# A change to a kernel

A Trainium2 kernel in Tile for eight cores. Each change is traced through the code before it is run; then its result is given, and at the end why.

## The inputs

From the reference program:

~~~python
kernel_name = 'mk_conv_preact_d2_conv_nchw256_r4_8675ad'
~~~

The reference program's inputs, by name, type and shape, before any split over the cores:

~~~text
x: bfloat16 [32, 64, 56, 56]
L0_conv_weight: bfloat16 [64, 64, 3, 3]
L0_conv_scale: bfloat16 [64]
L1_conv_v_reduce: bfloat16 [16, 64]
L1_conv_g_reduce: bfloat16 [16]
L1_conv_b_reduce: bfloat16 [16]
L1_conv_bn_gamma: bfloat16 [16]
L1_conv_bn_beta: bfloat16 [16]
L1_conv_bn_mean: bfloat16 [16]
L1_conv_bn_var: bfloat16 [16]
L1_conv_v_span: bfloat16 [784, 16]
L1_conv_g_span: bfloat16 [784]
L1_conv_b_span: bfloat16 [784]
~~~

## The kernel

This version passes the check below.

~~~python
import contextlib
import numpy as np
import ml_dtypes
from concourse import bass, mybir
from concourse.libnrt import PhysicalAddress, logical_to_physical_core_id, get_dma_mask_from_physical
BF = mybir.dt.bfloat16
F32 = mybir.dt.float32
AF = mybir.ActivationFunctionType
OP = mybir.AluOpType
E = mybir.EngineType
NP = 119
NQ = 117
NPC = 19
CHUNKS = [(0, 0, 2), (0, 2, 3), (0, 5, 3), (1, 0, 3), (1, 3, 3), (1, 6, 2)]
SENDS = [(0, 0, 1), (0, 1, 2), (0, 3, 2), (0, 5, 1), (0, 6, 2), (1, 0, 2), (1, 2, 1), (1, 3, 1)] + [(1, r, 1) for r in range(4, 8)]
NSB = 4
MAXR = 3
EPS = 1e-5
def input_shard_spec():
    return {"x": (("core_a", "core_b", "hbm"), None, None, None)}
def kernel(tc, ins, outs):
    nc = tc.nc
    out = outs[0]
    x = ins["x"]
    ident_d = nc.inline_tensor(np.eye(128, dtype=np.float32).astype(ml_dtypes.bfloat16), name="c_ident")
    pa = np.zeros((128, 128), np.float32)
    pb = np.zeros((128, 128), np.float32)
    for i in range(128):
        for j in range(128):
            if i // 2 == j // 2:
                pa[i, j] = 0.5
            if (i % 64) // 2 == (j % 64) // 2:
                pb[i, j] = 0.25
    pair_d = nc.inline_tensor(np.concatenate([pa, pb], axis=1), name="c_pair")
    e17 = np.zeros((17, NP), np.float32)
    mk = np.zeros((NP, 7), np.float32)
    for f in range(7):
        for j in range(17):
            e17[j, f * 17 + j] = 1.0
            mk[f * 17 + j, 6 - f] = 1.0
    e17_d = nc.inline_tensor(e17, name="c_e17")
    mk_d = nc.inline_tensor(mk, name="c_mask")
    Wp = nc.dram_tensor("wp_tab", [11, 16, 19 * 17], BF)
    Xd = [nc.dram_tensor(f"xpatch{P}", [3, 1241, 128], BF) for P in range(2)]
    recv = [nc.dram_tensor(f"recv{k}", [7, 128, 392 * n], BF) for k, (P, r0, n) in enumerate(SENDS[:-NSB])]
    with contextlib.ExitStack() as st:
        cpool = st.enter_context(tc.tile_pool(name="const", bufs=1))
        xpool = st.enter_context(tc.tile_pool(name="xp", bufs=1))
        wk = st.enter_context(tc.tile_pool(name="wk", bufs=2))
        xtp = st.enter_context(tc.tile_pool(name="xt", bufs=2))
        up = st.enter_context(tc.tile_pool(name="u", bufs=3))
        ps8 = st.enter_context(tc.psum_pool(name="ps8", bufs=1))
        rot = [0, 0]
        def banks2():
            j = (rot[0] + 1) // 2 % 3
            rot[0] = 2 * ((rot[0] + 1) // 2) + 2
            return ps8.tile([128, 2, 512], F32, name=f"pair{j}", offset=4096 * j)
        def bank_of6(dt=F32):
            j = rot[0] % 6
            rot[0] += 1
            return ps8.tile([128, 2048 // mybir.dt.size(dt)], dt, name=f"one{j}_{mybir.dt.size(dt)}", offset=2048 * j)
        def bank_small(dt=F32):
            j = 6 + rot[1] % 2
            rot[1] += 1
            return ps8.tile([128, 2048 // mybir.dt.size(dt)], dt, name=f"small{j}_{mybir.dt.size(dt)}", offset=2048 * j)
        opool = st.enter_context(tc.tile_pool(name="ov", bufs=1))
        xin = [opool.tile([128, 56, 56], BF, name=f"xin{P}", offset=6272 * P) for P in range(2)]
        def load_x(P, engs):
            for h in range(2):
                engs[h].dma_start(out=xin[P][:, 28 * h:28 * h + 28, :].rearrange("p h w -> p (h w)"),
                                  in_=x[2 * P:2 * P + 2, :, 28 * h:28 * h + 28, :].rearrange("b c h w -> (b c) (h w)"))
        load_x(0, (nc.sync, nc.scalar))
        cw = cpool.tile([64, 64, 9], BF, name="cw")
        nc.scalar.dma_start(out=cw[:], in_=ins["L0_conv_weight"][:].rearrange("o i kh kw -> o i (kh kw)"))
        pair = cpool.tile([128, 256], F32, name="pair")
        nc.gpsimd.dma_start(out=pair[:, :128], in_=pair_d[:, :128])
        ident = cpool.tile([128, 128], BF, name="ident")
        nc.gpsimd.dma_start(out=ident[:], in_=ident_d[:])
        csc = cpool.tile([64, 1], BF, name="csc")
        nc.scalar.dma_start(out=csc[:], in_=ins["L0_conv_scale"][:].rearrange("(p o) -> p o", o=1))
        epst = cpool.tile([128, 2], F32, name="epst")
        nc.vector.memset(epst[:, 0:1], EPS)
        nc.scalar.activation(out=epst[:, 1:2], in_=epst[:, 0:1], func=AF.Sqrt)
        vs = cpool.tile([49, 16, 16], BF, name="vs")
        nc.sync.dma_start(out=vs[:], in_=ins["L1_conv_v_span"][:].rearrange("(k g) j -> k g j", g=16))
        gs = cpool.tile([49, 16], BF, name="gs")
        nc.sync.dma_start(out=gs[:], in_=ins["L1_conv_g_span"][:].rearrange("(k g) -> k g", g=16))
        bs = cpool.tile([49, 16], BF, name="bs")
        nc.sync.dma_start(out=bs[:], in_=ins["L1_conv_b_span"][:].rearrange("(k g) -> k g", g=16))
        vr = cpool.tile([16, 64], BF, name="vr")
        nc.sync.dma_start(out=vr[:], in_=ins["L1_conv_v_reduce"][:])
        load_x(1, (nc.sync, nc.sync))
        sm = cpool.tile([16, 6], BF, name="sm")
        for i, n in enumerate(("g_reduce", "b_reduce", "bn_gamma", "bn_beta", "bn_mean", "bn_var")):
            nc.sync.dma_start(out=sm[:, i:i + 1], in_=ins["L1_conv_" + n][:].rearrange("(p o) -> p o", o=1))
        e17t = cpool.tile([17, NP], F32, name="e17t")
        nc.sync.dma_start(out=e17t[:], in_=e17_d[:])
        mask = cpool.tile([NP, 7], F32, name="mask")
        nc.sync.dma_start(out=mask[:], in_=mk_d[:])
        nc.sync.dma_start(out=pair[:, 128:], in_=pair_d[:, 128:])
        xs = [[opool.tile([128, 30, 58], BF, name=f"xs{P}{h}", offset=12544 + 3488 * (2 * P + h)) for h in range(2)] for P in range(2)]
        x1f = [xpool.tile([128, 3600], BF, name=f"x1n{P}") for P in range(2)]
        x1n = [t[:, :3360].rearrange("p (h w) -> p h w", w=60) for t in x1f]
        x1 = [xpool.tile([128, 56, 56], BF, name=f"x1_{P}") for P in range(2)]
        zt = cpool.tile([128, 384], BF, name="zt")
        nc.vector.memset(zt[:], 0.0)
        wrows = Wp[:].rearrange("k g f -> (k g) f")
        for (r0, r1) in ((0, 88), (88, 176)):
            nc.gpsimd.dma_start(out=wrows[r0:r1], in_=zt[:r1 - r0, :323])
        for P in range(2):
            for h in range(2):
                nc.gpsimd.memset(xs[P][h][:, 29 * h:29 * h + 1, :], 0.0)
                nc.gpsimd.memset(xs[P][h][:, :, 0:58:57], 0.0)
        for P in range(2):
            nc.gpsimd.memset(x1n[P][:, :, 56:60], 0.0)
            nc.gpsimd.memset(x1f[P][:, 3360:], 0.0)
        zv = zt[:].rearrange("p (w c) -> p w c", w=3)
        for P in range(2):
            nc.gpsimd.dma_start(out=Xd[P][:, 0:61, :].rearrange("w r c -> r w c"), in_=zv[:61])
            nc.gpsimd.dma_start(out=Xd[P][:, 1181:1241, :].rearrange("w r c -> r w c"), in_=zv[:60])
        sgw = cpool.tile([64, 9, 64], BF, name="sgw")
        dsc = cpool.tile([64, 64], BF, name="dsc")
        wc = cpool.tile([128, 9, 64], BF, name="wc")
        def conv_weights_a():
            nc.scalar.activation(out=sgw[:], in_=cw[:].rearrange("o i k -> o k i"), func=AF.Sign)
        def scale_diag():
            nc.vector.tensor_tensor(out=dsc[:], in0=ident[:64, :64], in1=csc[:, 0:1].to_broadcast([64, 64]), op=OP.mult)
        def conv_weights_b():
            ptw = banks2()
            for k in range(9):
                for h in range(2):
                    nc.tensor.matmul(ptw[64 * h:64 * h + 64, k // 8, (k % 8) * 64:(k % 8) * 64 + 64], lhsT=sgw[:, k, :], rhs=dsc[:],
                                     start=True, stop=True, skip_group_check=True)
            pf = ptw[:].rearrange("p a b -> p (a b)")
            for (k0, k1) in ((0, 3), (3, 9)):
                nc.vector.tensor_copy(out=wc[:, k0:k1].rearrange("p k o -> p (k o)"), in_=pf[:, 64 * k0:64 * k1])
        R = {}
        load = [0.0, 0.0]
        def warm(n):
            pw = bank_small()
            for _ in range(n):
                nc.tensor.matmul(pw[:, :384], lhsT=zt[:, :128], rhs=zt[:, :384], start=True, stop=True)
        sums = [cpool.tile([128, 2], F32, name=f"sums{P}") for P in range(2)]
        negm = [cpool.tile([128, 1], F32, name=f"negm{P}") for P in range(2)]
        def mean(P):
            for h in range(2):
                nc.vector.tensor_scalar(out=x1[P][:, 28 * h:28 * h + 28, :], in0=xin[P][:, 28 * h:28 * h + 28, :], scalar1=1.0, scalar2=0.0,
                                        op0=OP.mult, op1=OP.add, accum_out=sums[P][:, h:h + 1])
        def mean_pair(P):
            pm = bank_small()
            for h in range(2):
                if P == 0 and h == 1:
                    warm(2)
                nc.tensor.matmul(pm[:, :1], lhsT=pair[:, 0:128], rhs=sums[P][:, h:h + 1], start=(h == 0), stop=(h == 1))
            nc.vector.tensor_scalar(out=negm[P][:], in0=pm[:, :1], scalar1=-1.0 / 3136.0, scalar2=None, op0=OP.mult)
        SIGN = [(0, 1, 16, 0), (0, 16, 30, 15), (1, 0, 29, 27)]
        def sign(P, i):
            h, o0, o1, r0 = SIGN[i]
            nc.scalar.activation(out=xs[P][h][:, o0:o1, 1:57], in_=xin[P][:, r0:r0 + o1 - o0, :], func=AF.Sign,
                                 bias=negm[P][:, :1], scale=1.0)
        stats = {}
        def conv(P, c):
            if c == 0:
                stats[P] = wk.tile([128, 2, 4, 6], F32, name="stats")
            h, l0 = c // 2, 14 * (c % 2)
            pc = [bank_small() if (P, c) == (1, 3) else bank_of6() for _ in range(2)]
            for k in range(10):
                for b in range(2):
                    for s_ in range(2):
                        if k < 9:
                            kh, kw = k // 3, k % 3
                            lhsT = wc[64 * b:64 * b + 64, k, :]
                            rhs = xs[P][h][64 * b:64 * b + 64, l0 + 7 * s_ + kh:l0 + 7 * s_ + kh + 7, kw:kw + 56]
                        else:
                            lhsT = ident[64 * b:64 * b + 64, 64 * b:64 * b + 64]
                            rhs = xin[P][64 * b:64 * b + 64, 14 * c + 7 * s_:14 * c + 7 * s_ + 7, :]
                        nc.tensor.matmul(pc[b][64 * s_:64 * s_ + 64, :392], lhsT=lhsT, rhs=rhs, start=(k == 0), stop=(k == 9))
                yield
            def evac(b, copy=nc.scalar.copy):
                for s_ in range(2):
                    copy(out=x1[P][64 * b:64 * b + 64, 14 * c + 7 * s_:14 * c + 7 * s_ + 7, :].rearrange("p h w -> p (h w)"),
                         in_=pc[b][64 * s_:64 * s_ + 64, :392])
            def moments(b):
                nc.vector.bn_stats(out=stats[P][:, b, c, :], in_=pc[b][:, :392])
            if P == 0:
                order = ((moments, 0), (evac, 1), (moments, 1), (evac, 0)) if c == 0 else \
                    ((evac, 0), (evac, 1), (moments, 0), (moments, 1)) if c == 1 else \
                    ((moments, 0), (moments, 1), (evac, 0), (evac, 1))
                for f, b in order[:3]:
                    f(b)
                if c == 3:
                    yield
                order[3][0](order[3][1])
                yield
            elif c == 3:
                evac(0)
                evac(1)
                yield
                moments(0)
                yield
                moments(1)
                load[1] += 940
            else:
                evac(0)
                yield
                evac(1)
                yield
                moments(0)
                moments(1)
        def normalize(P):
            mv = wk.tile([128, 2, 2], F32, name="mv")
            for b in range(2):
                nc.vector.bn_aggr(out=mv[:, b, :], in_=stats[P][:, b].rearrange("p a b -> p (a b)"))
            msq = wk.tile([128, 2], F32, name="msq")
            nc.vector.tensor_tensor(out=msq[:], in0=mv[:, :, 0], in1=mv[:, :, 0], op=OP.mult)
            nc.vector.tensor_tensor(out=mv[:, :, 1], in0=mv[:, :, 1], in1=msq[:], op=OP.add)
            yield
            pm = bank_small()
            nc.tensor.matmul(pm[:, :4], lhsT=pair[:, 128:256], rhs=mv[:].rearrange("p b s -> p (b s)"), start=True, stop=True)
            yield
            g = wk.tile([128, 5], F32, name="g5")
            for b in range(2):
                nc.vector.tensor_copy(out=g[64 * b:64 * b + 64, 0:2], in_=pm[64 * b:64 * b + 64, 2 * b:2 * b + 2])
            nc.vector.scalar_tensor_tensor(out=g[:, 2:3], in0=g[:, 0:1], scalar=g[:, 0:1], in1=g[:, 1:2], op0=OP.mult, op1=OP.subtract)
            yield
            nc.scalar.activation(out=g[:, 2:3], in_=g[:, 2:3], func=AF.Sqrt, scale=-1.0, bias=epst[:, 0:1])
            yield
            nc.vector.reciprocal(out=g[:, 3:4], in_=g[:, 2:3])
            nc.vector.scalar_tensor_tensor(out=g[:, 4:5], in0=g[:, 0:1], scalar=-1.0, in1=g[:, 3:4], op0=OP.mult, op1=OP.mult)
            for (i0, i1) in ((0, 32), (32, 56)):
                (nc.vector if P == 0 else nc.gpsimd).tensor_scalar(out=x1n[P][:, i0:i1, 0:56], in0=x1[P][:, i0:i1, :],
                                                                   scalar1=g[:, 3:4], scalar2=g[:, 4:5], op0=OP.mult, op1=OP.add)
                yield
        def transposes(P, h):
            xts = wk.tile([112, 3, 5, 128], BF, name="xts")
            for b in range(3):
                pt = (bank_of6(BF) if b < 2 or P == 1 else bank_small(BF))[:].rearrange("p (k c) -> p k c", c=128)
                for k in range(5):
                    o = 1680 * h + 3 * k + b
                    nc.tensor.transpose(pt[:, k, :], x1f[P][:, o:o + 15 * 127 + 1:15], ident[:])
                src = pt[:112, :5, :].rearrange("p k c -> p (k c)")
                dst = xts[:, b].rearrange("p k c -> p (k c)")
                if P == 0:
                    yield
                    if b == 1:
                        nc.scalar.copy(out=dst, in_=src)
                    else:
                        nc.vector.tensor_copy(out=dst, in_=src)
                elif load[0] + 580 <= load[1] + 400:
                    nc.scalar.copy(out=dst, in_=src)
                    load[0] += 580
                else:
                    nc.vector.tensor_copy(out=dst, in_=src)
                    load[1] += 400
                if P == 1 and b > 0:
                    yield
            for (p0, p1) in ((0, 72), (72, 112)) if (P, h) == (0, 0) else ((0, 112),):
                nc.sync.dma_start(out=Xd[P][:, 61 + 560 * h + 5 * p0:61 + 560 * h + 5 * p1, :].rearrange("b (p k) c -> p b (k c)", k=5),
                                  in_=xts[p0:p1].rearrange("p b k c -> p b (k c)"))
        def rmaps(P):
            xr = x1n[P].rearrange("p (r f) (a t) -> p f t r a", f=7, t=3)
            r = wk.tile([NP, 2, 456], BF, name="r", bufs=1)
            R[P] = xpool.tile([NP, 7, 2, 3, 152], BF, name=f"R{P}")
            for tt in range(3):
                if P == 0:
                    if tt == 0:
                        pr = [bank_small() for _ in range(2)]
                    o = 152 * tt
                else:
                    pt = banks2()
                    pr = [pt[:, b] for b in range(2)]
                    o = 0
                for f in range(7):
                    for b in range(2):
                        nc.tensor.matmul(pr[b][:, o:o + 152].rearrange("p (r a) -> p r a", a=NPC),
                                         lhsT=WR[64 * b:64 * b + 64, 17 * f:17 * f + 128],
                                         rhs=xr[64 * b:64 * b + 64, f, 2 - tt, :, 0:NPC], start=(f == 0), stop=(f == 6),
                                         skip_group_check=True)
                if P == 1:
                    nc.scalar.activation(out=r[:, :, 152 * tt:152 * tt + 152], in_=pt[:NP, :, :152], func=AF.Relu, bias=stv[:, 1:2], scale=stv[:, 0:1])
                    load[0] += 304
                    yield
            if P == 0:
                yield
                for b in range(2):
                    nc.scalar.activation(out=r[:, b], in_=pr[b][:NP, :456], func=AF.Relu, bias=stv[:, 1:2], scale=stv[:, 0:1])
            yield
            for n in range(7):
                if n == 4:
                    yield
                eng = nc.vector if P == 0 and n < 5 else nc.gpsimd
                eng.tensor_scalar(out=R[P][:, n].rearrange("p b t m -> p (b t m)"), in0=r[:].rearrange("p b m -> p (b m)"),
                                  scalar1=mask[:, n:n + 1], scalar2=None, op0=OP.mult)
        U = {}
        pending = []
        wait = [0]
        def load_xt(k):
            P, r0, nr = CHUNKS[k]
            xt = xtp.tile([NQ, MAXR, NPC, 128], BF, name="xt")
            s = Xd[P][0:1, 0, :]
            for rr in range(nr):
                for p in range(3):
                    srcap = bass.AP(tensor=s.tensor, offset=p * 1241 * 128 + 7 * (r0 + rr) * 20 * 128,
                                    ap=[[20 * 128, 13], [128, 3], [1, NPC * 128]])
                    nc.sync.dma_start(out=xt[39 * p:39 * p + 39, rr].rearrange("p n c -> p (n c)"), in_=srcap)
            return xt
        def cols(tt):
            return NPC if 3 * (NPC - 1) + 2 - tt < 56 else NPC - 1
        def ugen(k, tt, xt, ra, rb):
            nr = rb - ra
            u = up.tile([NP, MAXR * NPC, 128], BF, name="U")
            U[(k, tt, ra)] = u
            wn = cols(tt)
            m = nr * wn * 2
            xv = xt[:, ra:rb, :wn].rearrange("p r n (b c) -> p r (n b) c", b=2)
            uv = u[:, :nr * wn].rearrange("p n (b c) -> p (n b) c", b=2)
            for gp in range(8):
                ps = banks2()
                for gi in range(2):
                    g = 2 * gp + gi
                    nc.tensor.matmul(ps[:, gi, :4 * m].rearrange("p (r n d) -> p r n d", r=nr, d=4), lhsT=T[:, tt, g, :],
                                     rhs=xv[:, :, :, 4 * g:4 * g + 4], start=True, stop=True)
                dst = uv[:, :, 8 * gp:8 * gp + 8].rearrange("p m (g d) -> p g m d", g=2)
                src = ps[:NP, :, :4 * m].rearrange("p g (m d) -> p g m d", d=4)
                ca, cd = 8 * m * 0.833 + 51, 8 * m * 1.04 + 65
                if load[0] + ca <= load[1] + cd:
                    nc.scalar.copy(out=dst, in_=src)
                    load[0] += ca
                else:
                    nc.vector.tensor_copy(out=dst, in_=src)
                    load[1] += cd
                yield
        def reduce(k, tt, ra, rb, delay=0):
            P, r0 = CHUNKS[k][0], CHUNKS[k][1] + ra
            nr = rb - ra
            u = U.pop((k, tt, ra))
            t = 2 - tt
            wn = cols(tt)
            for _ in range(delay):
                yield
            for rr in range(nr):
                ps = bank_small()
                for n in range(wn):
                    nc.tensor.matmul(ps[:, 14 * n:14 * n + 14].rearrange("p (b f) -> p b f", b=2), lhsT=u[:, rr * wn + n, :],
                                     rhs=R[P][:, :, :, tt, (r0 + rr) * NPC + n].rearrange("p f b -> p b f"), start=True, stop=True,
                                     skip_group_check=True)
                    if n == 9:
                        yield
                for b in range(2):
                    src = ps[64 * b:64 * b + 64, :14 * wn].rearrange("p (w b f) -> p b f w", b=2, f=7)[:, b]
                    dst = x1[P][64 * b:64 * b + 64, 7 * (r0 + rr):7 * (r0 + rr) + 7, t:56:3]
                    nc.vector.tensor_tensor(out=dst, in0=src, in1=dst, op=OP.add)
                    load[1] += 133 * 1.04 + 65
                if tt == 2:
                    for j, (Ps, rs, ns) in enumerate(SENDS):
                        if (Ps, rs + ns) == (P, r0 + rr + 1):
                            send(j)
                            pending.append([5, j])
                yield
        def drive(*gens, side=None):
            gens = [g for g in gens if g is not None]
            while gens:
                for g in list(gens):
                    try:
                        next(g)
                    except StopIteration:
                        gens.remove(g)
                if side is not None:
                    next(side, None)
                wait[0] -= 1
                for e in pending:
                    e[0] -= 1
                if pending and pending[0][0] <= 0 and wait[0] <= 0:
                    copy_out(pending.pop(0)[1])
                    wait[0] = 5
        def steps(g, n):
            for _ in range(n):
                next(g, None)
        sq = cpool.tile([16, 64], F32, name="sq")
        ssr = cpool.tile([16, 1], F32, name="ssr")
        sqs = cpool.tile([49, 16, 16], F32, name="sqs")
        ss = cpool.tile([49, 16], F32, name="ss")
        tmp16 = cpool.tile([16, 2], F32, name="tmp16")
        st17 = cpool.tile([17, 2], F32, name="st17")
        mhalf = cpool.tile([16, 1], F32, name="mhalf")
        nc.gpsimd.memset(mhalf[:], -0.5)
        nc.gpsimd.memset(st17[:, 0:1], 0.0)
        nc.gpsimd.memset(st17[:, 1:2], 1.0)
        wrd = cpool.tile([16, 2, 64], BF, name="wrd")
        WR = cpool.tile([128, 230], BF, name="WR")
        nc.gpsimd.memset(WR[:], 0.0)
        stv = cpool.tile([NP, 2], F32, name="stv")
        Wt = cpool.tile([49, 16, 17], BF, name="Wt")
        T = cpool.tile([NQ, 3, 16, 128], BF, name="T")
        nc.gpsimd.memset(T[:, :, :, NP:], 0.0)
        def span_sq():
            nc.vector.tensor_tensor(out=sqs[:], in0=vs[:], in1=vs[:], op=OP.mult)
        def span_sum():
            nc.vector.tensor_reduce(out=ss[:], in_=sqs[:], axis=mybir.AxisListType.X, op=OP.add)
        def span_sqrt():
            nc.scalar.activation(out=ss[:], in_=ss[:], func=AF.Sqrt)
        def weights_b():
            nc.vector.tensor_copy(out=Wt[:, :, 16], in_=bs[:])
            nc.vector.reciprocal(out=ss[:], in_=ss[:])
            nc.vector.tensor_tensor(out=ss[:], in0=ss[:], in1=gs[:], op=OP.mult)
            nc.vector.tensor_tensor(out=Wt[:, :, 0:16], in0=vs[:], in1=ss[:].unsqueeze(2).to_broadcast([49, 16, 16]),
                                    op=OP.mult)
            w0 = Wp[0:1, :, 0:1]
            nc.sync.dma_start(out=bass.AP(tensor=w0.tensor, offset=2 * 16 * 323 + 6 * 17, ap=[[17, 7], [16 * 323, 7], [323, 16], [1, 17]]),
                              in_=Wt[:])
            for qw in range(9):
                a, p = qw // 3, qw % 3
                srcap = bass.AP(tensor=w0.tensor, offset=qw * 16 * 323, ap=[[17, 13], [323, 48], [1, NP]])
                nc.sync.dma_start(out=T[39 * p + a:39 * p + 39:3, :, :, :NP].rearrange("q t g f -> q (t g) f"), in_=srcap)
        def reduce_sq():
            nc.vector.tensor_tensor(out=sq[:], in0=vr[:], in1=vr[:], op=OP.mult)
            nc.vector.tensor_reduce(out=ssr[:], in_=sq[:], axis=mybir.AxisListType.X, op=OP.add)
        def weights_b2():
            nc.gpsimd.tensor_tensor(out=ssr[:], in0=ssr[:], in1=mhalf[:], op=OP.pow)
            nc.gpsimd.tensor_tensor(out=ssr[:], in0=ssr[:], in1=sm[:, 0:1], op=OP.mult)
            for h in range(2):
                nc.gpsimd.tensor_scalar(out=wrd[:, h, :], in0=vr[:], scalar1=ssr[:, :1], scalar2=None, op0=OP.mult)
            nc.gpsimd.tensor_scalar(out=tmp16[:, 0:1], in0=sm[:, 5:6], scalar1=EPS, scalar2=None, op0=OP.add)
            nc.gpsimd.tensor_tensor(out=tmp16[:, 0:1], in0=tmp16[:, 0:1], in1=mhalf[:], op=OP.pow)
            nc.gpsimd.tensor_tensor(out=st17[:16, 0:1], in0=tmp16[:, 0:1], in1=sm[:, 2:3], op=OP.mult)
            nc.gpsimd.tensor_tensor(out=tmp16[:, 1:2], in0=sm[:, 1:2], in1=sm[:, 4:5], op=OP.subtract)
            nc.gpsimd.tensor_tensor(out=tmp16[:, 1:2], in0=tmp16[:, 1:2], in1=st17[:16, 0:1], op=OP.mult)
            nc.gpsimd.tensor_tensor(out=st17[:16, 1:2], in0=tmp16[:, 1:2], in1=sm[:, 3:4], op=OP.add)
        def weights_c():
            pw = bank_small()
            nc.tensor.matmul(pw[:, :16], lhsT=wrd[:].rearrange("j h c -> j (h c)"), rhs=ident[:16, :16], start=True, stop=True)
            nc.vector.tensor_copy(out=WR[:, 102:118], in_=pw[:, :16])
            pst = bank_small()
            nc.tensor.matmul(pst[:NP, :2], lhsT=e17t[:], rhs=st17[:], start=True, stop=True)
            nc.vector.tensor_copy(out=stv[:], in_=pst[:NP, :2])
        ms = tc.manual_schedule(engines={E.PE, E.Activation, E.DVE, E.SP})
        ms.__enter__()
        warm(14)
        mean(0)
        scale_diag()
        conv_weights_a()
        span_sq()
        mean_pair(0)
        span_sum()
        conv_weights_b()
        sign(0, 0)
        sign(0, 1)
        span_sqrt()
        sign(0, 2)
        warm(4)
        cv = {(P, c): conv(P, c) for P in range(2) for c in range(4)}
        weights_b()
        reduce_sq()
        weights_b2()
        steps(cv[0, 0], 11)
        mean(1)
        steps(cv[0, 1], 11)
        steps(cv[0, 2], 10)
        mean_pair(1)
        sign(1, 0)
        steps(cv[0, 2], 1)
        sign(1, 1)
        steps(cv[0, 3], 10)
        steps(cv[1, 0], 10)
        steps(cv[0, 3], 1)
        nm = normalize(0)
        next(nm)
        next(nm)
        next(nm)
        next(nm)
        steps(cv[0, 3], 1)
        steps(cv[1, 0], 2)
        steps(cv[1, 1], 9)
        drive(nm)
        drive(transposes(0, 0))
        weights_c()
        steps(cv[1, 1], 1)
        rot[0] -= 2
        drive(transposes(0, 1))
        xts_ = {0: load_xt(0)}
        steps(cv[1, 0], 1)
        sign(1, 2)
        rm = rmaps(0)
        next(rm)
        xts_[1] = load_xt(1)
        drive(cv[1, 1])
        next(rm)
        steps(cv[1, 2], 10)
        drive(rm)
        drive(cv[1, 2])
        steps(cv[1, 3], 11)
        load[:] = [1500.0, 400.0]
        def side():
            for _ in range(4):
                yield
            for _ in cv[1, 3]:
                yield
                yield
            for _ in range(8):
                yield
            for _ in normalize(1):
                for _ in range(2):
                    yield
            for _ in range(8):
                yield
            for h in range(2):
                yield from transposes(1, h)
            yield from rmaps(1)
        sd = side()
        land = [r_[:] for r_ in recv]
        for i in range(NSB):
            land.append(opool.tile([128, 7, 392], BF, name=f"land{i}", offset=5504 * i)[:].rearrange("p r f -> r p f"))
        with tc.collective(replica_groups=[list(range(8))], shared_outs=land, sems=len(SENDS) + 1) as cc:
            def parts(k):
                return [(0, 128)] if k < len(SENDS) - 1 else [(0, 64), (64, 128)]
            def send(k):
                P, r0, nr = SENDS[k]
                src = x1[P][:, 7 * r0:7 * (r0 + nr), :].rearrange("p h w -> p (h w)")
                for arm in tc.SwitchCoreId([E.Pool, E.SP], n=256):
                    rank = arm.logical % 8
                    base = arm.logical - rank
                    dst_p = logical_to_physical_core_id(base, arm.node_id_4)
                    pa_ = PhysicalAddress.from_phys(dst_p, node_id=arm.node_id_4)
                    if rank == 0:
                        if k == 0:
                            cc.wait_entry_barrier(synchronizes=land)
                        nc.sync.dma_start(out=out[2 * P:2 * P + 2, :, 7 * r0:7 * (r0 + nr), :].rearrange("b c h w -> (b c) (h w)"), in_=src)
                    else:
                        for i, (p0, p1) in enumerate(parts(k)):
                            cc.remote_dma(land[k][rank - 1, p0:p1], src[p0:p1], remote_sem=cc.sems[k + i], pid=pa_.pnc, routing_id=pa_.rid,
                                          dma_engine_mask=get_dma_mask_from_physical(int(arm) % 128, dst_p))
            def copy_out(k):
                P, r0, nr = SENDS[k]
                for arm in tc.SwitchCoreId([E.Pool, E.SP], n=256):
                    rank = arm.logical % 8
                    base = arm.logical - rank
                    if rank == 0:
                        dst_p = logical_to_physical_core_id(base, arm.node_id_4)
                        inc = 0
                        for r in range(1, 8):
                            sp = logical_to_physical_core_id(base + r, arm.node_id_4)
                            inc += bin(get_dma_mask_from_physical(sp, dst_p)).count("1")
                        for i, (p0, p1) in enumerate(parts(k)):
                            cc.wait_inc(cc.sems[k + i], inc, acquire=[land[k][:, p0:p1]])
                            dstap = bass.AP(tensor=out[0:1, 0:1, 0:1, 0:1].tensor, offset=((4 + 2 * P) * 64 + p0) * 3136 + 7 * r0 * 56,
                                            ap=[[3136, p1 - p0], [4 * 64 * 3136, 7], [1, 392 * nr]])
                            nc.sync.dma_start(out=dstap, in_=land[k][:, p0:p1].rearrange("r p f -> p r f"))
            prev = None
            for k in range(len(CHUNKS)):
                if k + 1 < len(CHUNKS) and k + 1 not in xts_:
                    xts_[k + 1] = load_xt(k + 1)
                nr = CHUNKS[k][2]
                units = [(tt, 0, nr) for tt in range(3)]
                if k == len(CHUNKS) - 1:
                    units[2:] = [(2, r, r + 1) for r in range(nr)]
                for (tt, ra, rb) in units:
                    drive(ugen(k, tt, xts_[k], ra, rb), reduce(*prev, delay=2 if rb - ra > 1 else 4) if prev else None, side=sd)
                    prev = (k, tt, ra, rb)
            drive(reduce(*prev))
            for e in pending:
                copy_out(e[1])
        ms.__exit__(None, None, None)
~~~

## The check

Each version is built for the chip and then run in the instruction-level simulator with its race detector on. The run must end, and the outputs must be finite and agree with the reference within bounds. A version can fail by a data race, a semaphore race, a deadlock, NaN or inf, wrong values, a read of memory that it has not written, or a refusal by the build. The simulator fills memory that was never written with NaN and refuses most reads of bytes that still belong to an earlier tile. Tile gives a tile its slot at its first write; tiles of one tag take their slots in the order in which the code first writes them, while other ready work may be reordered; a deadlock over slots is found when the kernel is built.

## Change 1, to the kernel above

~~~diff
--- before.py
+++ after.py
@@ -194,7 +194,7 @@
                 yield
             elif c == 3:
                 evac(0)
-                evac(1)
+                evac(1, nc.vector.tensor_copy)
                 yield
                 moments(0)
                 yield
@@ -203,7 +203,7 @@
             else:
                 evac(0)
                 yield
-                evac(1)
+                evac(1, nc.vector.tensor_copy if c == 1 else nc.scalar.copy)
                 yield
                 moments(0)
                 moments(1)
@@ -473,20 +473,20 @@
         steps(cv[1, 1], 9)
         drive(nm)
         drive(transposes(0, 0))
+        xts_ = {0: load_xt(0)}
+        drive(transposes(0, 1))
         weights_c()
         steps(cv[1, 1], 1)
-        rot[0] -= 2
-        drive(transposes(0, 1))
-        xts_ = {0: load_xt(0)}
         steps(cv[1, 0], 1)
         sign(1, 2)
         rm = rmaps(0)
         next(rm)
         xts_[1] = load_xt(1)
-        drive(cv[1, 1])
+        steps(cv[1, 1], 2)
         next(rm)
         steps(cv[1, 2], 10)
         drive(rm)
+        drive(cv[1, 1])
         drive(cv[1, 2])
         steps(cv[1, 3], 11)
         load[:] = [1500.0, 400.0]
@@ -498,8 +498,8 @@
                 yield
             for _ in range(8):
                 yield
-            for _ in normalize(1):
-                for _ in range(2):
+            for i, _ in enumerate(normalize(1)):
+                for _ in range(2 if i else 4):
                     yield
             for _ in range(8):
                 yield
@@ -551,6 +551,8 @@
                     xts_[k + 1] = load_xt(k + 1)
                 nr = CHUNKS[k][2]
                 units = [(tt, 0, nr) for tt in range(3)]
+                if k == 0:
+                    units[:1] = [(0, r, r + 1) for r in range(nr)]
                 if k == len(CHUNKS) - 1:
                     units[2:] = [(2, r, r + 1) for r in range(nr)]
                 for (tt, ra, rb) in units:
~~~

### Trace

1. The hunks in order.
 - Conv `c == 3`: `evac(1)` moves from ScalarE to VectorE (PSUM to bf16 `x1`).
 - Conv P=1, c=1: `evac(1)` likewise.
 - Main sequence: `load_xt(0)` (tag `xt`, reads `Xd[0]`) and `transposes(0, 1)` now precede `weights_c`; `rot[0] -= 2` is gone; `cv[1,1]` gets 2 steps early and is drained after `rmaps(0)`.
 - `side`: the first `normalize(1)` step waits 4 rounds instead of 2.
 - Chunk 0: unit tt=0 is split into two rows (tag `U`, 3 buffers).

2. New `evac` operands. `copy(out=..., in_=...)` fits `nc.vector.tensor_copy`. The Trainium skill's PSUM page allows VectorE to read PSUM, and the output is in SBUF. Input and output share partitions `64 * b + ...` only in the sense of `64 * s_` on input, the same offsets as before; each is a single tensor input. Legal.

3. Does early `load_xt(0)` read unwritten rows? Chunk 0 has r0=0, nr=2. The highest row is 7·20 + 12·20 + 2 + 18 = 400. `transposes(0, 0)` stores rows 61 to 420 in its first DMA (p 0 to 72), then to 620; rows 0 to 60 come from `zv`. Nothing from half 1 is needed. Closed by `61 + 560 * h + 5 * p1`.

4. Main bank rotation by hand, `rot[0]` from 0.
 - `conv_weights_b`: pair0, rot 2.
 - cv[0,0]: banks 2, 3, rot 4. cv[0,1]: 4, 5, rot 6. cv[0,2]: 0, 1, rot 8.
 - cv[0,3]: 2, 3, rot 10.
 - cv[1,0]: 10 % 6 = 4 and 5, rot 12.
 - cv[1,1]: 0, 1, rot 14.
 - `transposes(0, 0)`: b=0 takes 2, b=1 takes 3, b=2 a small bank; rot 16. cv[0,3] has finished with 2 and 3.
 Formerly `rot[0] -= 2` returned to 14, so `transposes(0, 1)` reused 2 and 3. Now it takes 16 % 6 = 4 and 17 % 6 = 5.

5. Are banks 4 and 5 free then? cv[1,0] has received 10 steps (k = 0 to 9), then `steps(cv[1, 0], 2)`: the first runs `evac(0)`, the second `evac(1)`. `moments(0)` and `moments(1)`, which do `bn_stats(... in_=pc[b][:, :392])`, run only at the later `steps(cv[1, 0], 1)`. That line still stands after `drive(transposes(0, 1))`. Both tiles are therefore live when the transposes claim their bytes.

6. Is this only a stall, or a cycle? `manual_schedule` lists PE, Activation, DVE and SP, so their streams keep written order. For b=0 of `transposes(0, 1)`:
 - PE: the transposes into `one4_2` at offset 8192 must wait until `one4_4` of cv[1,0] is released, which depends on all its accessors, the last being DVE `moments(0)`.
 - DVE: `nc.vector.tensor_copy(out=dst, in_=src)` for b=0 reads that transpose output and precedes `moments(0)` in the DVE stream.
 So the copy waits for PE, PE waits for `moments(0)`, and `moments(0)` sits behind the copy. The different name does not free the bytes, since the explicit offset is the same. The ring closes with no way out; SyncE, GpSimd and ScalarE hold nothing that would break it.

7. The next allocation: cv[1,2] starts at rot 18, banks 0 and 1, while cv[1,1] after `steps(cv[1, 1], 2)` has one matmul pass (k=9) and `evac(0)` done. The deferred `drive(cv[1, 1])` then holds `evac(1)` and both moments, after `steps(cv[1, 2], 10)`. PE would wait for later DVE work. The DVE work in between, the `mask` products of `rmaps(0)`, depends on PE matmuls issued before cv[1,2], and `evac(1)` on DVE depends on cv[1,1] matmuls, also earlier. That is a stall by itself, not a second cycle. With the old rotation cv[1,2] would have taken 4 and 5.

8. `weights_c` after the transposes: its two small-bank tiles are read at once, and `WR` and `stv` are still written before `rmaps(0)` uses them. Closed by the position of `rm = rmaps(0)`.

9. Chunk 0 split: units (0,0,1), (0,1,2), (1,0,2), (2,0,2). `U` is keyed by (k, tt, ra), and `reduce(*prev)` pops the same key. `SENDS` fires only at tt == 2, so sends are unchanged. At most two `U` tiles live against 3 buffers. In `side`, cv[1,3]'s moments on the small banks come by round 7, inside the first unit's nine rounds, before any `reduce` takes a small bank.

10. Weighing: the operand changes, the early load and the split hold. The lost rotation step makes `transposes(0, 1)` claim banks that wait on a DVE read queued behind the DVE copy of those same transposes. It depends on no timing, so the forecast is a deadlock over slots found while building.

Verdict before the run: it deadlocks (chance of passing: 4 in 100).

### Result

The version deadlocked.

~~~text
concourse.bass_interp.DeadlockException: Deadlock detected!
Tile land1_826 (needed by I-830, InstRemoteDMABroadcastHostgenTriggerAnt from kernel.py::513) is waiting for a slot of tag 'offset=5504 bytes=5504 bufs=1 align_bytes=32' of pool 'ov' (bufs=1); live tiles on the bytes of that tag's free slots: xin1_116.
Tile land2_827 (needed by I-830, InstRemoteDMABroadcastHostgenTriggerAnt from kernel.py::513) is waiting for a slot of tag 'offset=11008 bytes=5504 bufs=1 align_bytes=32' of pool 'ov' (bufs=1); live tiles on the bytes of that tag's free slots: xin1_116.
Tile one4_2_625 (needed by I-626, InstMatmult from kernel.py::240) is waiting for a slot of tag 'offset=8192 bytes=2048 bufs=1 align_bytes=32' of pool 'ps8' (bufs=1); all of that tag's slots are held by one4_4_486.
If the tiles on a line above must be live at the same time, raise bufs= for their tag or give some of them another tag.
If tiles on the same bytes must be live at the same time, give one of them other bytes, for example with offset= or a larger ring window.
Core 0, ins I-627, InstMatmult from kernel.py::240 deadlocked waiting for instruction I-626, InstMatmult from kernel.py::240 to start in instruction I-627
Core 0, ins I-628, InstMatmult from kernel.py::240 deadlocked waiting for instruction I-626, InstMatmult from kernel.py::240 to start in instruction I-628
Core 0, ins I-630, InstMatmult from kernel.py::240 deadlocked waiting for instruction I-627, InstMatmult from kernels/tile_own_0
~~~

## Trying a fix

Steps 4 to 6 found this ring: `one4_2_625` (I-626) waits at offset 8192 for `one4_4_486` of cv[1,0]. A repair can keep `transposes(0, 1)` off banks 4 and 5; restoring `rot[0] -= 2` beside it does, also returning cv[1,2] to those banks. The message is cut.

~~~diff
--- before.py
+++ after.py
@@ -475,4 +475,5 @@
         drive(transposes(0, 0))
         xts_ = {0: load_xt(0)}
+        rot[0] -= 2
         drive(transposes(0, 1))
         weights_c()
~~~

`transposes(0, 1)` reuses banks 2 and 3, whose copies precede it. cv[1,2] takes 4 and 5 after cv[1,0]'s moments; cv[1,1] keeps 0 and 1 with both evacuations done after 12 steps. The xin1 waits for `land1` and `land2` should clear downstream. In `side`, the small bank of `normalize(1)` spans rounds 19 to 21, and `reduce` takes the other at 21. A hidden fault in the moved rounds remains possible but unlikely. Chance of passing: 90 in 100.

The patched version was refused by the build.

~~~text
[INTERNAL_ERROR] [NCC_INLA001] Unhandled exception with message: === BIR verification failed ===
Reason: Output access pattern illegal partition step.
Instruction: I-830
Opcode: RemoteDMABroadcastHostgenTriggerAnt
Instruction Source: (RemoteDMABroadcastHostgenTriggerAnt: I-830)Source Kernel "test_kernel:timed_kernel"File "kernel.py",line 514
~~~

### A second try, on top of the first

The slot deadlock is gone: the build now gets past it, and a fault that it hid shows. The message names an illegal partition step in an output of I-830. Counted from the diff's line numbers, 514 is `with tc.collective(...)`, and the earlier message had I-830 need `land1_826` and `land2_827`. So I-830 likely carries `shared_outs`. The SBUF entries are rearranged `p r f -> r p f`, so dim 0 steps 392 elements where the tile's row is 2744; the Trainium skill's page SBUF — State Buffer requires one row there. That layout predates the change, and no changed line visibly alters it. A repair can hand over partition-first SBUF buffers and keep each sender's slice, also in `synchronizes` and `acquire`; changing the list where it is made covers these.

~~~diff
--- before.py
+++ after.py
@@ -511,5 +511,6 @@
         land = [r_[:] for r_ in recv]
         for i in range(NSB):
-            land.append(opool.tile([128, 7, 392], BF, name=f"land{i}", offset=5504 * i)[:].rearrange("p r f -> r p f"))
+            land.append(opool.tile([128, 7, 392], BF, name=f"land{i}", offset=5504 * i)[:])
+        view = [a if i < len(recv) else a.rearrange("p r f -> r p f") for i, a in enumerate(land)]
         with tc.collective(replica_groups=[list(range(8))], shared_outs=land, sems=len(SENDS) + 1) as cc:
             def parts(k):
@@ -529,5 +530,5 @@
                     else:
                         for i, (p0, p1) in enumerate(parts(k)):
-                            cc.remote_dma(land[k][rank - 1, p0:p1], src[p0:p1], remote_sem=cc.sems[k + i], pid=pa_.pnc, routing_id=pa_.rid,
+                            cc.remote_dma(view[k][rank - 1, p0:p1], src[p0:p1], remote_sem=cc.sems[k + i], pid=pa_.pnc, routing_id=pa_.rid,
                                           dma_engine_mask=get_dma_mask_from_physical(int(arm) % 128, dst_p))
             def copy_out(k):
@@ -543,8 +544,8 @@
                             inc += bin(get_dma_mask_from_physical(sp, dst_p)).count("1")
                         for i, (p0, p1) in enumerate(parts(k)):
-                            cc.wait_inc(cc.sems[k + i], inc, acquire=[land[k][:, p0:p1]])
+                            cc.wait_inc(cc.sems[k + i], inc, acquire=[land[k][:, p0:p1] if k < len(recv) else land[k][p0:p1]])
                             dstap = bass.AP(tensor=out[0:1, 0:1, 0:1, 0:1].tensor, offset=((4 + 2 * P) * 64 + p0) * 3136 + 7 * r0 * 56,
                                             ap=[[3136, p1 - p0], [4 * 64 * 3136, 7], [1, 392 * nr]])
-                            nc.sync.dma_start(out=dstap, in_=land[k][:, p0:p1].rearrange("r p f -> p r f"))
+                            nc.sync.dma_start(out=dstap, in_=view[k][:, p0:p1].rearrange("r p f -> p r f"))
             prev = None
             for k in range(len(CHUNKS)):
~~~

The four SBUF entries now start with a step of one row, 2744 elements, over 128 partitions. `view` gives every send and `copy_out` the same bytes as before, and `acquire` covers the same rows. The HBM entries stay as they were. The doubt is that the old layout stood in the passing version, so the refusal may have another source; the moved work is also still unsimulated. Chance of passing: 50 in 100.

The patched version passed the check.

The run confirms that restoring `rot[0] -= 2` cures the deadlock and that the partition-first list is accepted; nothing ran on a chip. It gives up the dropped decrement. That I-830 carries `shared_outs` was a guess, and why the starting kernel passed with the old layout stays open. The second patch names the same bytes in another dimension order and moves the same data, so it answers the build's check and is not shown to remove a fault that a chip would meet. "covers these" is false: `acquire`, the sends and the read in `copy_out` needed edits of their own. The SBUF page states its rule for compute-engine operands.

## Why change 1 failed

The rule, from the code and the message: of tiles placed by `offset=` whose bytes overlap, the one written later waits for the last use of the one written earlier, while `manual_schedule` keeps PE and DVE in written order. Before the change `rot[0] -= 2` protected these lines: it sent the transposes to banks 2 and 3, whose readers stand earlier in the written order, although `steps(cv[1, 0], 1)` came as late.

The second refusal names its own rule: the output access pattern of I-830 must have a legal partition step. The runs bear out that the `shared_outs` entries matter, since the build accepted the version once the four SBUF entries began with the partition dimension. They do not show what made the old form fail here, because the starting kernel passes with that form and no changed line touches it.

On a chip. The build stops while the instructions are being ordered, so no program exists and nothing reaches a chip.

The trace in hindsight. Steps 4 to 6 decided it. The first message confirms the claim on bank 4 and names `one4_4_486` as the holder; that this is the tile of cv[1,0], the late `moments(0)` and the PE/DVE ring follow from the code and agree with it. The trace did not foresee the second refusal.

Step 7 is false where the deferred drive "then holds `evac(1)` and both moments", with "one matmul pass (k=9) and `evac(0)` done" before. `steps(cv[1, 1], 9)` and `steps(cv[1, 1], 1)` already issue k=0 to 9, so `steps(cv[1, 1], 2)` issues `evac(0)` and `evac(1)`; only the moments remain. Its stall on banks 0 and 1 was not run. In the patched version the restored decrement gives cv[1,2] banks 4 and 5.

The build stopped first, so the result of the change did not test the early load or the chunk split, which the trace had closed. The patched version keeps both, and the moved `cv[1, 1]` steps as well, and passes with them together; no run tested any of them alone.

To carry over. When a change alters which bank a claim takes, or the order of claims and readers, in a manually ordered schedule, recount the banks and check that no claim waits for a use that itself waits for that claim, for example a reader queued behind the claim's own consumer on one engine.
